# Layer-0 attention: all eight heads formed on the vector engine, with the separate scalar/GpSimd path for the last head taken out

A Trainium2 kernel in raw Bass, reviewed for correctness before it was run.

## The reference

~~~python
import numpy as np
import jax
import jax.numpy as jnp
def _softmax(x, axis=-1):
    return jax.nn.softmax(x, axis=axis)
def _gelu(x):
    return jax.nn.gelu(x, approximate=True)
def _silu(x):
    return jax.nn.silu(x)
def _sigmoid(x):
    return jax.nn.sigmoid(x)
def _layernorm(x, axis=-1, eps=1e-5):
    m = jnp.mean(x, axis=axis, keepdims=True)
    v = jnp.var(x, axis=axis, keepdims=True)
    return (x - m) / jnp.sqrt(v + eps)
def _scatter_add(tgt, idx, src, axis=0):
    return tgt.at[idx].add(src)
def _segment_sum(src, seg, n):
    return jax.ops.segment_sum(src, seg, n)
kernel_name = 'mk_adj_preln_d2_adj_512_b33270'
def setup_inputs(seed: int = 0):
    np.random.seed(seed)
    _w = jnp.asarray
    def _rec_inputs():
        import jax
        import jax.numpy as jnp
        _gk = jax.random.key(seed)
        x = -0.0005207 + 1.001 * jax.random.normal(jax.random.fold_in(_gk, 1), (4096, 512), jnp.float32)
        _a = jax.random.bernoulli(jax.random.fold_in(_gk, 2), 0.00195312, (4096, 4096))
        _a = jnp.logical_or(_a, jnp.swapaxes(_a, -1, -2))
        _a = jnp.logical_or(_a, jnp.eye(4096, dtype=bool))
        _af = _a.astype(jnp.float32)
        _af = _af * jax.random.uniform(jax.random.fold_in(_gk, 3), (4096, 4096), jnp.float32, 0.05, 1e+09)
        adj = _af
        return x, adj
    x, adj = _rec_inputs()
    def _L0_gnn_setup():
        import jax, jax.numpy as jnp
        import numpy as np
        N, IN_DIM, H, D = (4096, 512, 8, 64)
        NEG = -1000000000.0
        key = jax.random.key(seed)
        k1, k2, k3, k4, k5, k6 = jax.random.split(key, 6)
        data = jax.random.normal(k1, (N, IN_DIM), dtype=jnp.float32)
        r = jax.random.uniform(k2, (N, N), dtype=jnp.float32)
        connectivity = jnp.where(r < 0.05, 0.0, NEG).astype(jnp.float32)
        lim_w = float(np.sqrt(6.0 / (IN_DIM + H * D)))
        W = jax.random.uniform(k3, (H * D, IN_DIM), jnp.float32, -lim_w, lim_w)
        b = jnp.zeros((H * D,), jnp.float32)
        lim_p = float(np.sqrt(6.0 / (H * D + 1)))
        src_proj = jax.random.uniform(k4, (1, H, D), jnp.float32, -lim_p, lim_p)
        trg_proj = jax.random.uniform(k5, (1, H, D), jnp.float32, -lim_p, lim_p)
        return {'data': data, 'connectivity': connectivity, 'W': W, 'b': b, 'src_proj': src_proj, 'trg_proj': trg_proj}
    _L0_gnn_all = _L0_gnn_setup()
    _L0_gnn_in = {k: v for k, v in _L0_gnn_all.items() if k in ('W', 'b', 'src_proj', 'trg_proj', )}
    del _L0_gnn_all
    def _L1_gnn_setup():
        import jax, jax.numpy as jnp
        import numpy as np
        N = 4096
        INPUT_DIM = 512
        KEY_DIM = 64
        OUT_DIM = 512
        N_HEADS = 8
        def _xavier_normal(key, shape, gain):
            fan_in, fan_out = (shape[-2], shape[-1])
            std = gain * (2.0 / (fan_in + fan_out)) ** 0.5
            return jax.random.normal(key, shape, dtype=jnp.float32) * std
        key = jax.random.key(seed)
        kx, ka, kk, kq, kv, ko = jax.random.split(key, 6)
        gain = 2.0 ** 0.5
        node_matrix = jax.random.normal(kx, (N, INPUT_DIM), dtype=jnp.float32)
        adjacency_matrix = jax.random.randint(ka, (N, N), 0, 2).astype(jnp.float32)
        Wks = _xavier_normal(kk, (N_HEADS, INPUT_DIM, KEY_DIM), gain)
        Wqs = _xavier_normal(kq, (N_HEADS, INPUT_DIM, KEY_DIM), gain)
        Wvs = _xavier_normal(kv, (N_HEADS, INPUT_DIM, KEY_DIM), gain)
        Wo = _xavier_normal(ko, (N_HEADS, KEY_DIM, OUT_DIM), gain)
        return {'node_matrix': node_matrix, 'adjacency_matrix': adjacency_matrix, 'Wks': Wks, 'Wqs': Wqs, 'Wvs': Wvs, 'Wo': Wo}
    _L1_gnn_all = _L1_gnn_setup()
    _L1_gnn_in = {k: v for k, v in _L1_gnn_all.items() if k in ('Wks', 'Wqs', 'Wvs', 'Wo', )}
    del _L1_gnn_all
    return {
        "x": x,
        "adj": adj,
        "L0_gnn_W": _L0_gnn_in["W"],
        "L0_gnn_b": _L0_gnn_in["b"],
        "L0_gnn_src_proj": _L0_gnn_in["src_proj"],
        "L0_gnn_trg_proj": _L0_gnn_in["trg_proj"],
        "L1_gnn_Wks": _L1_gnn_in["Wks"],
        "L1_gnn_Wqs": _L1_gnn_in["Wqs"],
        "L1_gnn_Wvs": _L1_gnn_in["Wvs"],
        "L1_gnn_Wo": _L1_gnn_in["Wo"],
    }
def reference(x, adj, L0_gnn_W, L0_gnn_b, L0_gnn_src_proj, L0_gnn_trg_proj, L1_gnn_Wks, L1_gnn_Wqs, L1_gnn_Wvs, L1_gnn_Wo):
    import jax
    import jax.numpy as jnp
    def _L0_gnn_ref(data, connectivity, W, b, src_proj, trg_proj):
        import jax, jax.numpy as jnp
        import numpy as np
        N, IN_DIM, H, D = (4096, 512, 8, 64)
        NEG = -1000000000.0
        data1 = (data @ W.T + b).reshape(N, H, D)
        src = jnp.einsum('nhd,xhd->nh', data1, src_proj)
        trg = jnp.einsum('nhd,xhd->nh', data1, trg_proj)
        e = src.T[:, :, None] + trg.T[:, None, :]
        e = jnp.where(e >= 0, e, 0.01 * e)
        e = e + connectivity[None, :, :]
        scores = jax.nn.softmax(e, axis=-1)
        out = jnp.einsum('hnm,hmd->hnd', scores, data1.transpose(1, 0, 2))
        out = out.transpose(1, 0, 2).reshape(N, H * D)
        return out
    def _L1_gnn_ref(node_matrix, adjacency_matrix, Wks, Wqs, Wvs, Wo):
        import jax, jax.numpy as jnp
        import numpy as np
        N = 4096
        INPUT_DIM = 512
        KEY_DIM = 64
        OUT_DIM = 512
        N_HEADS = 8
        def _xavier_normal(key, shape, gain):
            fan_in, fan_out = (shape[-2], shape[-1])
            std = gain * (2.0 / (fan_in + fan_out)) ** 0.5
            return jax.random.normal(key, shape, dtype=jnp.float32) * std
        n = adjacency_matrix.shape[0]
        adj = jnp.maximum(adjacency_matrix, jnp.eye(n, dtype=adjacency_matrix.dtype))
        keys = jnp.einsum('nj,hjk->hnk', node_matrix, Wks)
        queries = jnp.einsum('nj,hjk->hnk', node_matrix, Wqs)
        values = jnp.einsum('nj,hjk->hnk', node_matrix, Wvs)
        key_dim = Wks.shape[-1]
        atts = jnp.einsum('hqk,hmk->hqm', queries, keys) / key_dim ** 0.5
        atts = atts - 1e+16 * (1.0 - adj)[None, :, :]
        atts = jax.nn.softmax(atts, axis=-1)
        return jnp.einsum('hqm,hmk,hko->qo', atts, values, Wo)
    h = jnp.maximum(_layernorm(x, axis=-1), 0.0)
    x = x + _L0_gnn_ref(h, adj, L0_gnn_W, L0_gnn_b, L0_gnn_src_proj, L0_gnn_trg_proj)
    h = jnp.maximum(_layernorm(x, axis=-1), 0.0)
    x = x + _L1_gnn_ref(h, adj, L1_gnn_Wks, L1_gnn_Wqs, L1_gnn_Wvs, L1_gnn_Wo)
    return x
_drawn_inputs = setup_inputs
def setup_inputs(seed=0):
    import zlib
    import numpy as np
    out = dict(_drawn_inputs(seed))
    spreads = {'L0_gnn_b': (0.0, 0.1)}
    factors = {}
    for name, (base, spread) in spreads.items():
        noise = np.random.default_rng([zlib.crc32(name.encode()), seed]).standard_normal(out[name].shape)
        drawn = base * np.exp(spread * noise) if base else spread * noise
        out[name] = jnp.asarray(drawn.astype(out[name].dtype))
    for name, factor in factors.items():
        out[name] = (out[name] * factor).astype(out[name].dtype)
    return out
~~~

## The kernel before

This version passed the check below.

Parts that the change does not touch are left out, as marked.

~~~python
import math
from contextlib import ExitStack
import concourse.bass as bass
from concourse import mybir
F32 = mybir.dt.float32
F16 = mybir.dt.float16
BF16 = mybir.dt.bfloat16
ALU = mybir.AluOpType
ACT = mybir.ActivationFunctionType
AX = mybir.AxisListType
P = 128
N = 4096
F = 512
H = 8
D = 64
HP = H // 2
NT = N // P
KC = F // P
QB = 512
NB = N // QB
SUB = QB // P
EPS = 1e-5
G_RING = 8
P_RING = 8
DEN = 32
QUAD = P // DEN
QK_SCALE = 256.0
W_SCALE = 256.0
H_SCALE = 16.0
TERMS = ((0, 0), (0, 1), (1, 0))
C_ROW = 4096.0
CREDIT = 2 * HP * NT
T_FLOOR = -70.0
VK = 2 * D + 2
VL = D + 2
# ... lines 36 to 38 left out
def layer0_project(nc, T, DR):
    with ExitStack() as ctx:
        def sb(name, shape, dt=F32):
            return ctx.enter_context(nc.sbuf_tensor(name, shape, dt))
        def pb(name, shape, dt=F32):
            return ctx.enter_context(nc.psum_tensor(name, shape, dt))
        def sem(name):
            return ctx.enter_context(nc.semaphore("a_" + name))
# ... lines 47 to 76 left out
        setup, amp = small[:, 1, 0:KC * 2 * H], small[0:NT, 2, :]
        s_passed = sem("waits_passed")
        s_w = sem("w_in")
        s_row = [sem(f"row_in{s}") for s in range(SUB)]
# ... lines 81 to 110 left out
        def _(sp):
# ... lines 112 to 116 left out
            sp.dma_start(bcol[:, :], DR["bcol"]).then_inc(s_w, 16)
            sp.dma_start(bias[:, :], DR["b"].partition_broadcast(P)).then_inc(s_w, 16)
            sp.sem_inc(s_rank, SUB)
            with sp.Fori(0, NB) as g:
# ... lines 121 to 126 left out
        def load_x(pool, g):
            for s in range(SUB):
                wait_apart(pool, s_h, g * SUB + (s + 1), s_passed)
                pool.dma_start(xg[:, s, :], DR["x"][bass.ds(g * QB + s * P, P), :]).then_inc(s_x[s], 16)
        def in_blocks(eng, body):
# ... lines 132 to 135 left out
        def _(pool):
# ... lines 137 to 140 left out
            def weigh_v(g, s):
                pool.wait_ge(s_v, g * SUB + (s + 1 + SUB))
                rows = T["V"][:, bass.ds(g * SUB + s, 1), :, :].rearrange("p a h k -> p (a h) k")
                nc.gpsimd.tensor_tensor(rows[:, :, 0:D], rows[:, :, 0:D], w[:, s, :].unsqueeze(2).to_broadcast([P, H, D]),
                                        ALU.mult).then_inc(s_vw, 1)
            def body(g, last):
                if not last:
# ... lines 148 to 153 left out
        def _(dve):
# ... lines 155 to 159 left out
            nc.vector.scalar_tensor_tensor(out=wS[:, 1, :, :], in0=wT[:, :, :], scalar=W_SCALE, in1=wS[:, 0, :, :],
                                           op0=ALU.mult, op1=ALU.subtract).then_inc(s_ws, 1)
            dve.wait_ge(s_wh, 2)
            nc.vector.scalar_tensor_tensor(out=wpjS[:, 1, :, :], in0=wpj[:, :, :], scalar=W_SCALE, in1=wpjS[:, 0, :, :],
                                           op0=ALU.mult, op1=ALU.subtract).then_inc(s_ws, 1)
            def bn(g, s):
                dve.wait_ge(s_x[s], g * 16 + 16)
                nc.vector.bn_stats(stats[:, s, :], xg[:, s, :]).then_inc(s_chain, 1)
            def aggregate(g):
                wait_apart(dve, s_chain, g * (SUB + 1) + SUB, s_passed)
                for s in range(SUB):
                    nc.vector.bn_aggr(mv[:, s, :], stats[:, s, :]).then_inc(s_mv, 1)
            def norm(g):
# ... lines 173 to 175 left out
                nc.vector.scalar_tensor_tensor(out=nmr[:, :], in0=mv[:, :, 0], scalar=-1.0, in1=rstd[:, :],
                                               op0=ALU.mult, op1=ALU.mult).then_inc(s_norm, 1)
            def rank(g, s):
                dve.wait_ge(s_row[s], g * 16 + 16)
                nc.vector.reduce_max(T["amax"][:, bass.ds(g * SUB + s, 1)], rows[s][:, :], AX.X).then_inc(s_rank, 1)
            def store_v(g, s):
                dve.wait_ge(s_vp, g * SUB + (s + 1))
                rows = T["V"][:, bass.ds(g * SUB + s, 1), :, :].rearrange("p a h k -> p (a h) k")
                nc.vector.scalar_tensor_tensor(out=rows[:, :, 0:D], in0=vp[s][:, :].rearrange("p (h k) -> p h k", h=H),
                                               scalar=1.0 / (W_SCALE * H_SCALE),
                                               in1=bias[:, :].rearrange("p (h k) -> p h k", h=H),
                                               op0=ALU.mult, op1=ALU.add).then_inc(s_v, 1)
            def clamp_t(g):
                dve.wait_ge(s_tq, g + 1)
                dve.wait_ge(s_wv, g * 4 + 4)
                nc.vector.tensor_scalar(tc[:, :, :], tq[:, :, H:2 * H], T_FLOOR, None, ALU.max).then_inc(s_tc, 1)
                dve.wait_ge(s_tc, g * 2 + 1)
                nc.vector.scalar_tensor_tensor(out=tz[:, :, :], in0=tq[:, :, H:2 * H], scalar=1.0 / 99.0, in1=tc[:, :, :],
                                               op0=ALU.mult, op1=ALU.add).then_inc(s_tc, 1)
            for s in range(SUB):
                bn(0, s)
            aggregate(0)
            norm(0)
            def body(g, last):
                for c in range(KC):
                    dve.wait_ge(s_hTh, g * KC + (c + 1))
                    nc.vector.scalar_tensor_tensor(out=hT[:, 1, c, :], in0=tp[c % 2][:, :], scalar=H_SCALE, in1=hT[:, 0, c, :],
                                                   op0=ALU.mult, op1=ALU.subtract).then_inc(s_hT, 1)
                rank(g, 0)
                if not last:
# ... lines 206 to 222 left out
        def _(act):
# ... lines 224 to 230 left out
            def root(g):
                act.wait_ge(s_mv, g * SUB + SUB)
                nc.scalar.activation(std[:, :], mv[:, :, 1], ACT.Sqrt, bias=eps[:, :]).then_inc(s_std, 1)
            def relu(g):
                act.wait_ge(s_norm, g + 1)
# ... lines 236 to 240 left out
            def body(g, last):
# ... lines 242 to 248 left out
                act.wait_ge(s_st, g + 1)
                nc.scalar.activation(r_sb[:, :], st[0:H, :], ACT.Exp, scale=0.99).then_inc(s_r, 1)
                act.wait_ge(s_r, g + 1)
                act.dma_start(DR["r"][:, bass.ds(g * QB, QB)], r_sb[:, :]).then_inc(s_rout, 16)
                act.wait_ge(s_tc, g * 2 + 2)
                nc.scalar.activation(T["u"][:, bass.ds(g * SUB, SUB), :], tc[:, :, :], ACT.Exp, scale=-0.99).then_inc(s_wv, 1)
                act.wait_ge(s_vw, g * SUB + 1)
                nc.scalar.activation(w[:, :, :], tz[:, :, :], ACT.Exp, scale=0.99).then_inc(s_wv, 1)
                heads = T["V"][:, bass.ds(g * SUB, SUB), :, :].rearrange("p s (i x) k -> p s i x k", x=2)
                by_x = tz[:, :, :].rearrange("p s (i x) -> p s i x", x=2)
                for x in range(2):
                    nc.scalar.activation(heads[:, :, :, x, D + x], by_x[:, :, :, x], ACT.Exp, scale=0.99).then_inc(s_wv, 1)
                if not last:
                    root(g + 1)
# ... lines 263 to 266 left out
        def _(pe):
# ... lines 268 to 281 left out
            def body(g, last):
# ... lines 283 to 296 left out
                for s in range(SUB):
# ... lines 298 to 303 left out
                    if s == 1:
                        wait_apart(pe, s_st, g + 1, s_passed)
                        for u in range(SUB):
                            mm = nc.tensor.transpose(tq[:, u, :], st[:, u * P:(u + 1) * P], T["identf"][0:2 * H, 0:2 * H])
                        mm.then_inc(s_tq, 1)
            in_blocks(pe, body)
            pe.wait_ge(s_rank, SUB + NT)
            nc.tensor.transpose(amp, T["amax"][:, :], T["identf"][:, :]).then_inc(s_amp, 1)
def layer0_attention(nc, T, DR):
    PAIR = 2
    LOADS = NT // PAIR
    STAGES = 4
    A_RING = 2
    P_STEPS = 2
    LIFTED = 1
    HV = H - LIFTED
    SHIFT_AHEAD = 3
    BANKS = HP + 1
    COPY_STEP, STORE_LOAD = 1, 9
    TURN_STEPS = (3, 5, 7, 9, 11)
    FIN_LAG = 2
    D_RING, MB_RING = 4, 3
    SIGN_AHEAD, MASK_LAG = 2, 3
    DIAG_LOAD, DIAG_MAX, DIAG_SUB, DIAG_SIGN, DIAG_STORE = 6, 18, 20, 24, 5
    USES = [(LOADS + MB_RING - 1 - i) // MB_RING for i in range(MB_RING)]
    with ExitStack() as ctx:
        def sb(name, shape, dt=F32):
            return ctx.enter_context(nc.sbuf_tensor(name, shape, dt))
        def pb(name, shape, dt=F32):
            return ctx.enter_context(nc.psum_tensor(name, shape, dt))
        def sem(name):
            return ctx.enter_context(nc.semaphore("b_" + name))
        R = sb("b_R", [P, 2, H, QB])
        am = sb("b_am", [P, 2, QB])
        stage = sb("b_stage", [P, STAGES, PAIR, QB])
        PT = sb("b_P", [P, P_STEPS, H, QB])
        AS = sb("b_AS", [P, P_STEPS, QB])
        G = sb("b_G", [P, P_STEPS, LIFTED, QB])
        nu = sb("b_nu", [P, NT, LIFTED])
        oT = sb("b_oT", [P, BANKS, QB])
        rden = sb("b_rden", [P, SUB, HP, 2])
        o = sb("b_o", [P, 2, SUB, P])
        xg = sb("b_xg", [P, SUB, F])
        rm = sb("b_rm", [P, QB])
        D2 = sb("b_D2", [P, D_RING, QB])
        MB = sb("b_MB", [P, MB_RING, PAIR, QB], BF16)
        dg = sb("b_dg", [P, SUB, P])
        MD = sb("b_MD", [P, SUB, P], BF16)
        acc = [pb(f"b_acc{i}", [P, QB]) for i in range(HP)]
        den = pb("b_den", [P, QB])
        A = [pb(f"b_A{i}", [P, QB]) for i in range(A_RING)]
        turned = pb("b_turned", [P, QB])
        banks = [*acc, den]
        s_passed = sem("waits_passed")
        s_zero = sem("den_zeroed")
        s_am = [sem(f"amax_in{i}") for i in range(2)]
        s_R = [sem(f"r_in{i}") for i in range(2)]
        s_stage = [sem(f"adj_in{i}") for i in range(STAGES)]
        s_sub = sem("adj_shifted")
        s_exp = sem("adj_exp")
        s_expS = sem("adj_exp_sbuf")
        s_nu = sem("u_negated")
        s_gap = sem("r_over_u")
        s_G = sem("max_of_r_and_u")
        s_P = sem("p_by_vector")
        s_Pp = sem("p_by_gpsimd")
        s_used = sem("p_used")
        s_copy = sem("acc_copied")
        s_turn = sem("acc_transposed")
        s_rd = sem("den_inverted")
        s_o = sem("o_scaled")
        s_fin = sem("x1_part_done")
        s_x = sem("x_in")
        s_rm = sem("row_limit")
        s_d2 = sem("adj_less_limit")
        s_sign = sem("mask_tiles")
        s_mt = [sem(f"mask_stored{i}") for i in range(MB_RING)]
        s_dg = sem("diagonals_in")
# ... lines 382 to 394 left out
        def _(sp):
            def load_r(nb, par):
                sp.dma_start(am[:, par, :], DR["amax"][bass.ds(nb * QB, QB)].partition_broadcast(P)).then_inc(s_am[par], 16)
                for h in range(H):
                    sp.dma_start(R[:, par, h, :], DR["r"][h, bass.ds(nb * QB, QB)].partition_broadcast(P)).then_inc(s_R[par], 16)
            def load_a(nb, k):
                src = DR["adjT"][k * PAIR * P:(k + 1) * PAIR * P, bass.ds(nb * QB, QB)]
                sp.dma_start(stage[:, k % STAGES, :, :], src.rearrange("(m p) n -> p m n", p=P)).then_inc(s_stage[k % STAGES], 16)
            def store_mask(nb, j):
                wait_apart(sp, s_sign, nb * NT + (PAIR * j + PAIR), s_passed)
                sp.dma_start(DR["mt"][bass.ds(nb * P, P), j * PAIR * QB:(j + 1) * PAIR * QB],
                             MB[:, j % MB_RING, :, :].rearrange("p m n -> p (m n)")).then_inc(s_mt[j % MB_RING], 16)
# ... lines 407 to 410 left out
            def store_diagonals(nb):
                for i in range(MB_RING):
                    wait_apart(sp, s_mt[i], nb * (16 * USES[i]) + 16 * USES[i], s_passed)
                wait_apart(sp, s_dsign, nb + 1, s_passed)
                for s in range(SUB):
                    sp.dma_start(DR["mt"][bass.ds(nb * P, P), bass.ds(nb * (SUB * QB) + (s * QB + s * P), P)],
                                 MD[:, s, :]).then_inc(s_md, 16)
            def store(nb):
                wait_apart(sp, s_fin, nb * HP + 2 * HP, s_passed)
                sp.dma_start(DR["x1"][bass.ds(nb * QB, QB), :].rearrange("(s p) f -> p s f", p=P), xg[:, :, :]).then_inc(s_out, 16)
                wait_apart(sp, s_out, nb * 16 + 16, s_passed)
            load_r(0, 0)
            def body(nb, half, par, first, last):
                for k in range(LOADS):
                    if not (first and k < STAGES):
                        wait_apart(sp, s_exp, nb * NT + (PAIR * (k - STAGES) + PAIR), s_passed)
                        wait_apart(sp, s_expS, nb * NT + (PAIR * (k - STAGES) + PAIR), s_passed)
                    load_a(nb, k)
                    if k >= MASK_LAG:
                        store_mask(nb, k - MASK_LAG)
                    elif not first:
                        store_mask(nb - 1, LOADS + k - MASK_LAG)
                    if k == DIAG_STORE and not first:
                        store_diagonals(nb - 1)
                    if k == DIAG_LOAD:
                        if not first:
                            wait_apart(sp, s_dsign, nb + 0, s_passed)
                        load_diagonals(nb)
                    if k == STAGES and not last:
                        if not first:
                            wait_apart(sp, s_sub, nb * NT, s_passed)
                            wait_apart(sp, s_P, nb * (NT * HV), s_passed)
                            wait_apart(sp, s_gap, nb * (NT * LIFTED), s_passed)
                        load_r(nb + 1, 1 - par)
                    if k == STORE_LOAD:
                        if not first:
                            store(nb - 1)
                        sp.dma_start(xg[:, :, :], DR["x"][bass.ds(nb * QB, QB), :].rearrange("(s p) f -> p s f", p=P)).then_inc(s_x, 16)
            each_block(sp, body)
            for j in range(LOADS - MASK_LAG, LOADS):
                store_mask(NB - 1, j)
            store_diagonals(NB - 1)
            store(NB - 1)
            sp.wait_ge(s_md, 16 * SUB * NB)
        @block.gpsimd
        def _(pool):
            pool.sem_inc(s_fin, HP)
            def limit(nb, half, par):
                wait_apart(pool, s_am[par], half * 16 + 16, s_passed)
                nc.gpsimd.tensor_scalar(rm[:, :], am[:, par, :], 1.0, None, ALU.max).then_inc(s_rm, 1)
            limit(0, 0, 0)
            def shift_adj(nb, half, par, m):
                if m == 0:
                    pool.wait_ge(s_am[par], half * 16 + 16)
                if m % PAIR == 0:
                    k = m // PAIR
                    pool.wait_ge(s_stage[k % STAGES], nb * (16 * LOADS // STAGES) + 16 * (k // STAGES + 1))
                tile = stage[:, m // PAIR % STAGES, m % PAIR, :]
                if m == 0:
                    pool.wait_ge(s_rm, nb + 1)
                if not (isinstance(nb, int) and nb == 0 and m < D_RING):
                    pool.wait_ge(s_sign, nb * NT + (m - D_RING + 1))
                nc.gpsimd.tensor_tensor(D2[:, m % D_RING, :], tile, rm[:, :], ALU.subtract).then_inc(s_d2, 1)
                nc.gpsimd.tensor_tensor(tile, tile, am[:, par, :], ALU.subtract).then_inc(s_sub, 1)
            def add_o(nb, hp):
                if hp == 0:
                    pool.wait_ge(s_x, nb * 16 + 16)
                pool.wait_ge(s_o, nb * HP + (hp + 2))
                cols = slice(hp * P, (hp + 1) * P)
                nc.gpsimd.tensor_tensor(xg[:, :, cols], xg[:, :, cols], o[:, hp % 2, :, :], ALU.add).then_inc(s_fin, 1)
            def mask_lifted(nb, m, first):
                pool.wait_ge(s_expS, nb * NT + (m + 1))
                if not (first and m < P_STEPS):
                    pool.wait_ge(s_used, nb * NT + (m - P_STEPS + 1))
                for i in range(LIFTED):
                    pool.wait_ge(s_G, nb * (NT * LIFTED) + (m * LIFTED + i + 1))
                    nc.gpsimd.tensor_tensor(PT[:, m % P_STEPS, HV + i, :], G[:, m % P_STEPS, i, :], AS[:, m % P_STEPS, :],
                                            ALU.mult).then_inc(s_Pp, 1)
            def body(nb, half, par, first, last):
                for m in range(NT):
                    if m == 0:
                        for ahead in range(SHIFT_AHEAD):
                            shift_adj(nb, half, par, ahead)
                    if m + SHIFT_AHEAD < NT:
                        shift_adj(nb, half, par, m + SHIFT_AHEAD)
                    mask_lifted(nb, m, first)
                    if m == DIAG_SUB:
                        pool.wait_ge(s_dmax, nb + 1)
                        nc.gpsimd.tensor_tensor(dg[:, :, :], dg[:, :, :], rm[:, :].rearrange("p (s n) -> p s n", s=SUB),
                                                ALU.subtract).then_inc(s_dsub, 1)
                    if m == NT - 2 and not last:
                        limit(nb + 1, half + par, 1 - par)
                    if not first and m - FIN_LAG - 1 in TURN_STEPS[1:]:
                        add_o(nb - 1, TURN_STEPS[1:].index(m - FIN_LAG - 1))
            each_block(pool, body)
            for hp in range(HP):
                add_o(NB - 1, hp)
        @block.scalar
        def _(act):
            act.wait_ge(s_nu, 1)
            def exp_adj(nb, m, first):
                act.wait_ge(s_sub, nb * NT + (m + 1))
                if not (first and m < A_RING):
                    act.wait_ge(s_P, nb * (NT * HV) + (m - A_RING + 1) * HV)
                tile = stage[:, m // PAIR % STAGES, m % PAIR, :]
                nc.scalar.activation(A[m % A_RING][:, :], tile, ACT.Exp).then_inc(s_exp, 1)
                if not (first and m < P_STEPS):
                    act.wait_ge(s_Pp, nb * (NT * LIFTED) + (m - P_STEPS + 1) * LIFTED)
                nc.scalar.activation(AS[:, m % P_STEPS, :], tile, ACT.Exp).then_inc(s_expS, 1)
            def max_lifted(nb, half, par, m):
                if m == 0:
                    act.wait_ge(s_R[par], half * (16 * H) + 16 * H)
                for i in range(LIFTED):
                    nc.scalar.activation(G[:, m % P_STEPS, i, :], R[:, par, HV + i, :], ACT.Relu,
                                         bias=nu[:, m, i:i + 1]).then_inc(s_gap, 1)
                for i in range(LIFTED):
                    act.wait_ge(s_gap, nb * (NT * LIFTED) + (m * LIFTED + i + 1))
                    nc.scalar.activation(G[:, m % P_STEPS, i, :], G[:, m % P_STEPS, i, :], ACT.Identity,
                                         bias=T["u"][:, m, HV + i:HV + i + 1]).then_inc(s_G, 1)
            def sign(nb, m, first):
                j = m // PAIR
                act.wait_ge(s_d2, nb * NT + (m + 1))
                if m % PAIR == 0 and not (first and j < MB_RING):
                    act.wait_ge(s_mt[j % MB_RING], nb * (16 * USES[j % MB_RING]) + 16 * (j // MB_RING))
                nc.scalar.activation(MB[:, j % MB_RING, m % PAIR, :], D2[:, m % D_RING, :], ACT.Sign).then_inc(s_sign, 1)
            def copy_acc(nb, b):
                if b == 0:
                    act.wait_ge(s_used, nb * NT + NT)
                    act.wait_ge(s_turn, nb * BANKS + BANKS)
                nc.scalar.activation(oT[:, b, :], banks[b][:, :], ACT.Copy).then_inc(s_copy, 1)
            def body(nb, half, par, first, last):
                for m in range(NT):
                    exp_adj(nb, m, first)
                    max_lifted(nb, half, par, m)
                    if m == 0:
                        for ahead in range(SIGN_AHEAD):
                            sign(nb, ahead, first)
                    if m + SIGN_AHEAD < NT:
                        sign(nb, m + SIGN_AHEAD, first)
                    if m == DIAG_SIGN:
                        act.wait_ge(s_dsub, nb + 1)
                        if not first:
                            act.wait_ge(s_md, nb * (16 * SUB))
                        nc.scalar.activation(MD[:, :, :], dg[:, :, :], ACT.Sign).then_inc(s_dsign, 1)
                    if m == COPY_STEP and not first:
                        for b in range(BANKS):
                            copy_acc(nb - 1, b)
            each_block(act, body)
            for b in range(BANKS):
                copy_acc(NB - 1, b)
        @block.vector
        def _(dve):
            nc.vector.memset(den[:, :], 0.0).then_inc(s_zero, 1)
            dve.sem_inc(s_o, 1)
            nc.vector.tensor_scalar(nu[:, :, :], T["u"][:, :, HV:H], -1.0, None, ALU.mult).then_inc(s_nu, 1)
            def finish(nb, b):
                dve.wait_ge(s_turn, nb * BANKS + (b + 1 + BANKS))
                if b == 0:
                    view = turned[:, :].rearrange("p (s i j) -> p s i j", s=SUB, i=HP)
                    nc.vector.reciprocal(rden[:, :, :, :], view[:, :, :, 0:2]).then_inc(s_rd, 1)
                    return
                hp = b - 1
                dve.wait_ge(s_fin, nb * HP + (hp + 3))
                dve.wait_ge(s_rd, nb + 1)
                nc.vector.tensor_tensor(o[:, hp % 2, :, :].rearrange("p s (x d) -> p s x d", x=2),
                                        turned[:, :].rearrange("p (s x d) -> p s x d", s=SUB, x=2),
                                        rden[:, :, hp, :].unsqueeze(3).to_broadcast([P, SUB, 2, D]), ALU.mult).then_inc(s_o, 1)
            def body(nb, half, par, first, last):
                for m in range(NT):
                    if m == 0:
                        dve.wait_ge(s_R[par], half * (16 * H) + 16 * H)
                    dve.wait_ge(s_exp, nb * NT + (m + 1))
                    if not (first and m < P_STEPS):
                        dve.wait_ge(s_used, nb * NT + (m - P_STEPS + 1))
                    for h in range(HV):
                        nc.vector.scalar_tensor_tensor(out=PT[:, m % P_STEPS, h, :], in0=R[:, par, h, :],
                                                       scalar=T["u"][:, m, h:h + 1], in1=A[m % A_RING][:, :],
                                                       op0=ALU.max, op1=ALU.mult).then_inc(s_P, 1)
                    if m == DIAG_MAX:
                        dve.wait_ge(s_dg, nb * (16 * SUB) + 16 * SUB)
# ... lines 591 to 598 left out
        def _(pe):
            pe.wait_ge(s_zero, 1)
            pe.sem_inc(s_turn, BANKS)
            def turn(nb, b):
                pe.wait_ge(s_copy, nb * BANKS + BANKS)
                if b == 1:
                    pe.wait_ge(s_rd, nb + 1)
                else:
                    pe.wait_ge(s_o, nb * HP + (b if b else 1))
                for s in range(SUB):
                    mm = nc.tensor.transpose(turned[:, s * P:(s + 1) * P], oT[:, (b - 1) % BANKS, s * P:(s + 1) * P], T["identf"][:, :])
                mm.then_inc(s_turn, 1)
            def body(nb, half, par, first, last):
                for m in range(NT):
                    for h in range(H):
                        if m == 0 and h % 2 == 0 and not first:
                            pe.wait_ge(s_copy, nb * BANKS + (h // 2 + 1 - BANKS))
                        if h < HV:
                            pe.wait_ge(s_P, nb * (NT * HV) + (m * HV + h + 1))
                        else:
                            pe.wait_ge(s_Pp, nb * (NT * LIFTED) + (m * LIFTED + h - HV + 1))
                        x = h % 2
                        nc.tensor.matmul(acc[h // 2][x * D:(x + 1) * D, :], T["V"][:, m, h, 0:D], PT[:, m % P_STEPS, h, :],
                                         start=(m == 0), stop=(m == NT - 1))
                    if m == 0 and not first:
                        pe.wait_ge(s_copy, nb * BANKS)
                    for x in range(2):
                        for i in range(HP):
                            h = 2 * i + x
                            mm = nc.tensor.matmul(den[i * DEN:i * DEN + 2, :], T["V"][:, m, h, D:D + 2], PT[:, m % P_STEPS, h, :],
                                                  start=(m == 0 and x == 0), stop=(m == NT - 1 and x == 1),
                                                  tile_position=(0, i * DEN))
                    mm.then_inc(s_used, 1)
                    if not first and m in TURN_STEPS:
                        turn(nb - 1, TURN_STEPS.index(m))
# ... lines 634 to 636 left out
def layer1_project(nc, T, DR):
    RING = 4
    UNSCALE = QK_SCALE / (W_SCALE * H_SCALE)
    PAIRS = 2 * HP
    with ExitStack() as ctx:
        def sb(name, shape, dt=F32):
            return ctx.enter_context(nc.sbuf_tensor(name, shape, dt))
        def pb(name, shape, dt=F32):
            return ctx.enter_context(nc.psum_tensor(name, shape, dt))
        def sem(name):
            return ctx.enter_context(nc.semaphore("c_" + name))
# ... lines 648 to 650 left out
        W = [sb(f"c_w{x}", [P, KC, F]) for x in "qkv"]
        WS = [sb(f"c_w{x}S", [P, 2, KC, F], F16) for x in "qkv"]
# ... lines 653 to 663 left out
        vp = [pb(f"c_vp{i}", [P, F]) for i in range(2)]
        s_passed = sem("waits_passed")
        s_w = sem("w_in")
        s_x = [sem(f"x_in{s}") for s in range(SUB)]
# ... lines 668 to 689 left out
        def _(sp):
# ... lines 691 to 695 left out
            with sp.Fori(0, NB) as g:
                for j in range(PAIRS):
                    sp.wait_ge(s_lo, g * PAIRS + (j + 1))
                    row, i, to = (j % HP) * P, j % RING, "qk"[j // HP]
                    for half, tile in (("h", hi), ("l", lo)):
                        sp.dma_start(DR[to + half][row:row + P, bass.ds(g * QB, QB)], tile[:, i, :]).then_inc(s_qout[i], 16)
                for s in range(SUB):
                    sp.wait_ge(s_v, g * SUB + (s + 3))
# ... lines 704 to 713 left out
        def _(pool):
# ... lines 715 to 719 left out
            with pool.Fori(0, NB) as g:
                for s in range(SUB):
                    wait_apart(pool, s_h, g * SUB + (s + 1), s_passed)
                    pool.dma_start(xg[:, s, :], DR["x1"][bass.ds(g * QB + s * P, P), :]).then_inc(s_x[s], 16)
        @block.vector
        def _(dve):
# ... lines 726 to 728 left out
            def aggregate(g):
                wait_apart(dve, s_chain, g * (SUB + 1) + SUB, s_passed)
                for s in range(SUB):
                    nc.vector.bn_aggr(mv[:, s, :], stats[:, s, :]).then_inc(s_mv, 1)
            def norm(g):
# ... lines 734 to 736 left out
                nc.vector.scalar_tensor_tensor(out=nmr[:, :], in0=mv[:, :, 0], scalar=-1.0, in1=rstd[:, :],
                                               op0=ALU.mult, op1=ALU.mult).then_inc(s_norm, 1)
            for s in range(SUB):
                bn(0, s)
            aggregate(0)
            norm(0)
            for i in range(3):
                dve.wait_ge(s_wh, i + 1)
                nc.vector.scalar_tensor_tensor(out=WS[i][:, 1, :, :], in0=W[i][:, :, :], scalar=W_SCALE, in1=WS[i][:, 0, :, :],
                                               op0=ALU.mult, op1=ALU.subtract).then_inc(s_ws, 1)
            def body(g, last):
                for c in range(KC):
                    dve.wait_ge(s_hTh, g * KC + (c + 1))
                    nc.vector.scalar_tensor_tensor(out=hT[:, 1, c, :], in0=tp[c][:, :], scalar=H_SCALE, in1=hT[:, 0, c, :],
                                                   op0=ALU.mult, op1=ALU.subtract).then_inc(s_hT, 1)
                for j in range(PAIRS):
                    dve.wait_ge(s_hi, g * PAIRS + (j + 1))
                    nc.vector.scalar_tensor_tensor(out=lo[:, j % RING, :], in0=qp[j % 2][:, :], scalar=UNSCALE,
                                                   in1=hi[:, j % RING, :], op0=ALU.mult, op1=ALU.subtract).then_inc(s_lo, 1)
                    if not last and j < SUB:
                        bn(g + 1, j)
# ... lines 758 to 768 left out
        def _(act):
            act.wait_ge(s_eps, 1)
            act.wait_ge(s_vset, 2)
            def root(g):
                act.wait_ge(s_mv, g * SUB + SUB)
                nc.scalar.activation(std[:, :], mv[:, :, 1], ACT.Sqrt, bias=eps[:, :]).then_inc(s_std, 1)
            def relu(g, s):
                if s == 0:
# ... lines 777 to 835 left out
def layer1_attention(nc, T, DR):
    TILES = 2 * HP * NT
    PAIR = 2 * NT
    STEPS = HP * NT
    LAG = 2
    F_RING, H_RING = 4, 8
    H_STEPS = H_RING // 2
    GROUPS = 4
    PER = NT // GROUPS
    MC = N // QB
    GUARDS = 2 * SUB * MC
    CW = 1024
    CH = N // CW
    CHUNKS = SUB * CH
    M1_USES = HP + SUB
    ROW_OPS = CH + 1
    MASK_OPS = 2 + SUB * ROW_OPS
    FIRST_G, LAST_G = 5, 28
    CROW_STEP = 30
    S_RING = 3
    K = D + 1
    COPY_STEP, NORM_STEP, TURN_STEP, BACK_STEP, WO_STEP, STORE_STEP = LAG, 3, 5, 7, 11, 28
    EXP_SCALE = 1.0 / (QK_SCALE * QK_SCALE * D ** 0.5)
    P_SHIFT = math.log(4096.0) / EXP_SCALE
    MASK_FLOOR = -32768.0 / EXP_SCALE
# ... lines 861 to 864 left out
    FIRST_C = (HP - 2) * NT + 12
    CHUNK_STEPS = [FIRST_C + 5 * ci // 2 for ci in range(CHUNKS)]
    SETUP_STEP, DIAG_STEP = FIRST_C - 1, FIRST_C - 9
    S_USES = [(CHUNKS + S_RING - 1 - i) // S_RING for i in range(S_RING)]
    POOL_SLOTS = (0, 1, 2, 3)
    PER_RING = (F_RING - len(POOL_SLOTS), len(POOL_SLOTS))
    SPLITS = tuple(n * TILES // F_RING for n in PER_RING)
# ... lines 872 to 875 left out
    with ExitStack() as ctx:
        def sb(name, shape, dt=F32):
            return ctx.enter_context(nc.sbuf_tensor(name, shape, dt))
        def pb(name, shape, dt=F32):
            return ctx.enter_context(nc.psum_tensor(name, shape, dt))
        def sem(name):
            return ctx.enter_context(nc.semaphore("d_" + name))
        KA = sb("d_KA", [P, 2, 2, N], F16)
        KB = sb("d_KB", [P, 2, N], F16)
        V = sb("d_V", [P, NT, 2, VK], F16)
        QA = sb("d_QA", [P, 2, 2, QB], F16)
        QL = sb("d_QL", [P, 2, 2, QB], F16)
        MR = sb("d_MR", [P, SUB, N], BF16)
        MT = sb("d_MT", [P, NT, QB], BF16)
# ... lines 890 to 892 left out
        PF = sb("d_PF", [P, F_RING, QB])
        PH = sb("d_PH", [P, H_RING, QB], F16)
        PL = sb("d_PL", [P, H_RING, QB], F16)
# ... lines 896 to 911 left out
        misc1 = pb("d_misc1", [P, QB])
        s_passed = sem("waits_passed")
        s_const = sem("const_in")
        s_set = sem("constants_set")
# ... lines 916 to 948 left out
        def load_q(sp, par, hp, nb):
            for x in range(2):
                row = (2 * hp + x) * D
                for half in range(2):
                    sp.dma_start(QA[half * D:(half + 1) * D, par, x, :], DR["qh"][row:row + D, bass.ds(nb * QB, QB)]).then_inc(s_Q[par], 16)
                sp.dma_start(QL[0:D, par, x, :], DR["ql"][row:row + D, bass.ds(nb * QB, QB)]).then_inc(s_Q[par], 16)
        def load_kb(sp, hp, i):
# ... lines 956 to 978 left out
        def _(sp):
# ... lines 980 to 993 left out
            def store(nb):
                wait_apart(sp, s_m1, nb * M1_USES + (M1_USES + 1), s_passed)
                sp.dma_start(DR["out"][bass.ds(nb * QB, QB), :].rearrange("(s p) f -> p s f", p=P), xr[:, :, :]).then_inc(s_out, 16)
                wait_apart(sp, s_out, nb * 16 + 16, s_passed)
            def body(nb, first):
                for hp in range(HP):
                    nxt, par = (hp + 1) % HP, (hp + 1) % 2
                    for mb in range(NT):
                        step = hp * NT + mb
                        if mb == 0:
                            wait_apart(sp, s_S, nb * TILES + (hp * PAIR + CREDIT), s_passed)
                            load_q(sp, par, nxt, nb if hp < HP - 1 else (nb + 1) % NB)
                            load_ka(sp, par, nxt)
                        if mb % PER == PER - 1:
                            sp.wait_ge(s_S, nb * TILES + (hp * PAIR + 2 * (mb + 1) + CREDIT))
                            load_kb(sp, nxt, mb // PER)
                            if hp == HP - 1:
                                load_mt(sp, (nb + 1) % NB, mb // PER)
                        if mb % PER == LAG:
                            i = (mb // PER - 1) % GROUPS
                            if not (first and step < PER):
                                sp.wait_ge(s_used, nb * STEPS + (step - LAG + H_STEPS))
                                load_v(sp, nxt if mb > PER else hp, i)
                        if step == DIAG_STEP:
# ... lines 1018 to 1324 left out
def build(nc, DR):
    with ExitStack() as ctx:
        def sb(name, shape, dt=F32):
            return ctx.enter_context(nc.sbuf_tensor(name, shape, dt))
        T = {
# ... lines 1330 to 1332 left out
        with ExitStack() as layer0:
            def sb0(name, shape, dt=F32):
                return layer0.enter_context(nc.sbuf_tensor(name, shape, dt))
# ... lines 1336 to 1341 left out
_SCRATCH = [("amax", (N,), F32), ("r", (H, N), F32), ("x1", (N, F), F32), ("mt", (NB * P, NT * QB), BF16), ("v1", (HP, N, 2 * VK), F16),
            ("qh", (F, N), F16), ("ql", (F, N), F16), ("kh", (F, N), F16), ("kl", (F, N), F16)]
def kernel(**inputs):
# ... lines 1345 to 1362 left out
    DR = {k[3:]: nc.dram_tensor(k, v.shape, mybir.dt.from_np(v.dtype), kind="ExternalInput").ap() for k, v in arrays.items()}
    DR |= {k: nc.dram_tensor(f"scratch_{k}", shape, dt, kind="Internal").ap() for k, shape, dt in _SCRATCH}
    DR["out"] = nc.dram_tensor("out_dram", (N, F), F32, kind="ExternalOutput").ap()
# ... lines 1366 to 1368 left out
~~~

## The change

The layer-0 attention previously formed seven heads' probabilities on VectorE with one fused max-and-multiply, and the eighth by two ScalarE activations plus a GpSimd multiply against an SBUF copy of the exponentials. This version sets `HV = H`, so VectorE forms all eight heads with the same fused instruction from the PSUM tile `A`. The buffers `AS`, `G` and `nu`, their five semaphores and every wait on them are removed. ScalarE now does one Exp per step instead of two, and GpSimd keeps the shifts, the mask differences and the residual adds.

~~~diff
--- before.py
+++ after.py
@@ -314,10 +314,9 @@
     LOADS = NT // PAIR
     STAGES = 4
     A_RING = 2
     P_STEPS = 2
-    LIFTED = 1
-    HV = H - LIFTED
+    HV = H
     SHIFT_AHEAD = 3
     BANKS = HP + 1
     COPY_STEP, STORE_LOAD = 1, 9
     TURN_STEPS = (3, 5, 7, 9, 11)
@@ -336,11 +335,8 @@
         R = sb("b_R", [P, 2, H, QB])
         am = sb("b_am", [P, 2, QB])
         stage = sb("b_stage", [P, STAGES, PAIR, QB])
         PT = sb("b_P", [P, P_STEPS, H, QB])
-        AS = sb("b_AS", [P, P_STEPS, QB])
-        G = sb("b_G", [P, P_STEPS, LIFTED, QB])
-        nu = sb("b_nu", [P, NT, LIFTED])
         oT = sb("b_oT", [P, BANKS, QB])
         rden = sb("b_rden", [P, SUB, HP, 2])
         o = sb("b_o", [P, 2, SUB, P])
         xg = sb("b_xg", [P, SUB, F])
@@ -360,14 +356,9 @@
         s_R = [sem(f"r_in{i}") for i in range(2)]
         s_stage = [sem(f"adj_in{i}") for i in range(STAGES)]
         s_sub = sem("adj_shifted")
         s_exp = sem("adj_exp")
-        s_expS = sem("adj_exp_sbuf")
-        s_nu = sem("u_negated")
-        s_gap = sem("r_over_u")
-        s_G = sem("max_of_r_and_u")
         s_P = sem("p_by_vector")
-        s_Pp = sem("p_by_gpsimd")
         s_used = sem("p_used")
         s_copy = sem("acc_copied")
         s_turn = sem("acc_transposed")
         s_rd = sem("den_inverted")
@@ -423,9 +414,8 @@
             def body(nb, half, par, first, last):
                 for k in range(LOADS):
                     if not (first and k < STAGES):
                         wait_apart(sp, s_exp, nb * NT + (PAIR * (k - STAGES) + PAIR), s_passed)
-                        wait_apart(sp, s_expS, nb * NT + (PAIR * (k - STAGES) + PAIR), s_passed)
                     load_a(nb, k)
                     if k >= MASK_LAG:
                         store_mask(nb, k - MASK_LAG)
                     elif not first:
@@ -439,9 +429,8 @@
                     if k == STAGES and not last:
                         if not first:
                             wait_apart(sp, s_sub, nb * NT, s_passed)
                             wait_apart(sp, s_P, nb * (NT * HV), s_passed)
-                            wait_apart(sp, s_gap, nb * (NT * LIFTED), s_passed)
                         load_r(nb + 1, 1 - par)
                     if k == STORE_LOAD:
                         if not first:
                             store(nb - 1)
@@ -477,24 +466,15 @@
                     pool.wait_ge(s_x, nb * 16 + 16)
                 pool.wait_ge(s_o, nb * HP + (hp + 2))
                 cols = slice(hp * P, (hp + 1) * P)
                 nc.gpsimd.tensor_tensor(xg[:, :, cols], xg[:, :, cols], o[:, hp % 2, :, :], ALU.add).then_inc(s_fin, 1)
-            def mask_lifted(nb, m, first):
-                pool.wait_ge(s_expS, nb * NT + (m + 1))
-                if not (first and m < P_STEPS):
-                    pool.wait_ge(s_used, nb * NT + (m - P_STEPS + 1))
-                for i in range(LIFTED):
-                    pool.wait_ge(s_G, nb * (NT * LIFTED) + (m * LIFTED + i + 1))
-                    nc.gpsimd.tensor_tensor(PT[:, m % P_STEPS, HV + i, :], G[:, m % P_STEPS, i, :], AS[:, m % P_STEPS, :],
-                                            ALU.mult).then_inc(s_Pp, 1)
             def body(nb, half, par, first, last):
                 for m in range(NT):
                     if m == 0:
                         for ahead in range(SHIFT_AHEAD):
                             shift_adj(nb, half, par, ahead)
                     if m + SHIFT_AHEAD < NT:
                         shift_adj(nb, half, par, m + SHIFT_AHEAD)
-                    mask_lifted(nb, m, first)
                     if m == DIAG_SUB:
                         pool.wait_ge(s_dmax, nb + 1)
                         nc.gpsimd.tensor_tensor(dg[:, :, :], dg[:, :, :], rm[:, :].rearrange("p (s n) -> p s n", s=SUB),
                                                 ALU.subtract).then_inc(s_dsub, 1)
@@ -506,28 +486,14 @@
             for hp in range(HP):
                 add_o(NB - 1, hp)
         @block.scalar
         def _(act):
-            act.wait_ge(s_nu, 1)
             def exp_adj(nb, m, first):
                 act.wait_ge(s_sub, nb * NT + (m + 1))
                 if not (first and m < A_RING):
                     act.wait_ge(s_P, nb * (NT * HV) + (m - A_RING + 1) * HV)
                 tile = stage[:, m // PAIR % STAGES, m % PAIR, :]
                 nc.scalar.activation(A[m % A_RING][:, :], tile, ACT.Exp).then_inc(s_exp, 1)
-                if not (first and m < P_STEPS):
-                    act.wait_ge(s_Pp, nb * (NT * LIFTED) + (m - P_STEPS + 1) * LIFTED)
-                nc.scalar.activation(AS[:, m % P_STEPS, :], tile, ACT.Exp).then_inc(s_expS, 1)
-            def max_lifted(nb, half, par, m):
-                if m == 0:
-                    act.wait_ge(s_R[par], half * (16 * H) + 16 * H)
-                for i in range(LIFTED):
-                    nc.scalar.activation(G[:, m % P_STEPS, i, :], R[:, par, HV + i, :], ACT.Relu,
-                                         bias=nu[:, m, i:i + 1]).then_inc(s_gap, 1)
-                for i in range(LIFTED):
-                    act.wait_ge(s_gap, nb * (NT * LIFTED) + (m * LIFTED + i + 1))
-                    nc.scalar.activation(G[:, m % P_STEPS, i, :], G[:, m % P_STEPS, i, :], ACT.Identity,
-                                         bias=T["u"][:, m, HV + i:HV + i + 1]).then_inc(s_G, 1)
             def sign(nb, m, first):
                 j = m // PAIR
                 act.wait_ge(s_d2, nb * NT + (m + 1))
                 if m % PAIR == 0 and not (first and j < MB_RING):
@@ -540,9 +506,8 @@
                 nc.scalar.activation(oT[:, b, :], banks[b][:, :], ACT.Copy).then_inc(s_copy, 1)
             def body(nb, half, par, first, last):
                 for m in range(NT):
                     exp_adj(nb, m, first)
-                    max_lifted(nb, half, par, m)
                     if m == 0:
                         for ahead in range(SIGN_AHEAD):
                             sign(nb, ahead, first)
                     if m + SIGN_AHEAD < NT:
@@ -561,9 +526,8 @@
         @block.vector
         def _(dve):
             nc.vector.memset(den[:, :], 0.0).then_inc(s_zero, 1)
             dve.sem_inc(s_o, 1)
-            nc.vector.tensor_scalar(nu[:, :, :], T["u"][:, :, HV:H], -1.0, None, ALU.mult).then_inc(s_nu, 1)
             def finish(nb, b):
                 dve.wait_ge(s_turn, nb * BANKS + (b + 1 + BANKS))
                 if b == 0:
                     view = turned[:, :].rearrange("p (s i j) -> p s i j", s=SUB, i=HP)
@@ -612,12 +576,9 @@
                 for m in range(NT):
                     for h in range(H):
                         if m == 0 and h % 2 == 0 and not first:
                             pe.wait_ge(s_copy, nb * BANKS + (h // 2 + 1 - BANKS))
-                        if h < HV:
-                            pe.wait_ge(s_P, nb * (NT * HV) + (m * HV + h + 1))
-                        else:
-                            pe.wait_ge(s_Pp, nb * (NT * LIFTED) + (m * LIFTED + h - HV + 1))
+                        pe.wait_ge(s_P, nb * (NT * HV) + (m * HV + h + 1))
                         x = h % 2
                         nc.tensor.matmul(acc[h // 2][x * D:(x + 1) * D, :], T["V"][:, m, h, 0:D], PT[:, m % P_STEPS, h, :],
                                          start=(m == 0), stop=(m == NT - 1))
                     if m == 0 and not first:
~~~

## The check

The check is the build for the chip, then a run in the instruction-level simulator with its race detector on. The run must end, and the outputs must be finite and agree with the reference within bounds. The ways it can end:

A. it passes
B. a data race: two accesses to the same memory (SBUF, PSUM or DRAM) that nothing orders, a PSUM bank conflict among them
C. a semaphore race: a wait that different increments can meet, or an increment or clear that is not ordered with a wait and can change what the wait sees
D. deadlock or hang: instructions wait on each other for ever, whether the build finds the cycle, the simulator stops, or the run times out
E. NaN or inf turns up in an output or on the way
F. wrong values: finite, but they differ from the reference by more than the check allows
G. a read of memory that was never written or still holds another tile's data, or an access out of bounds
H. the build refuses the kernel: no space, an operand or instruction that the hardware rules do not allow, or a check of the builder such as low-precision accumulation
I. the chip stops the program with an error

## The review, before the run

The main risk in a removal like this is that a deleted wait also ordered something else. Each buffer is checked below against the waits that remain.

**P tiles (`PT`).** DVE is now the only writer, for h = 0..7. It is guarded by `dve.wait_ge(s_used, nb * NT + (m - P_STEPS + 1))`. PE reads each head after `pe.wait_ge(s_P, nb * (NT * HV) + (m * HV + h + 1))`. Each step makes 8 increments and each block 256, so block nb starts at 256·nb. The last wait is 2048, equal to the total. The layer-1 counter `s_S` is already waited on above that, so the size is nothing new.

**`A` in PSUM.** ACT waits for `(m - A_RING + 1) * HV`, that is 8(m-1) within the block. All eight reads of step m-2 are then done before its bank is rewritten. DVE may be reading the other bank at that time. Safe.

**`stage`.** With `s_expS` gone, a slot is reloaded after `s_exp` alone. The only ScalarE read of the tile is now the Exp that increments `s_exp`, and it waited on `s_sub`. GpSimd's read into `D2` comes before that subtraction in program order. It is also covered by SP's earlier `store_mask(k - 4)` wait, through `s_sign` and `s_d2`.

**`R` and `am`.** ACT no longer reads `R`, so `s_gap` has nothing left to protect. DVE's reads are covered by `s_P` at `nb * (NT * HV)`, and GpSimd's reads of `am` by `s_sub` at `nb * NT`. The waits on `s_R` and `s_am` are passed before the next loads increment those semaphores.

**GpSimd without `mask_lifted`.** This place deserves the least trust, because the removed waits held GpSimd back.
- `D2` is still bounded by `s_sign`, at ring depth 4.
- Tiles are still bounded by `s_stage`, and `dg` by `s_dmax`.
- `xg` and `o` are still bounded by `s_x` and `s_o`.
- `rm` is rewritten by `limit(nb + 1, ...)` at m = 30. The last D2 subtraction of the block was issued at m = 28 and the `dg` subtraction at m = 24, both on the same engine. What remains is a same-engine write after read, like the existing pair that reads `tile` into `D2` and then overwrites `tile` with no wait between, which passed.
- The next read of `rm` still has `pool.wait_ge(s_rm, nb + 1)`.

**ScalarE.** The wait on `s_nu` only guarded `nu`. The remaining operations keep `s_sub`, `s_d2`, `s_mt`, `s_dsub`, `s_md`, `s_used` and `s_turn`.

**Deadlock.** Only waits and their producers were removed, so no new cross-engine edge appears except head 7 moving to `s_P`. Two tight places:
- SP at k = 9 waits for `add_o(nb-1, 3)` at GpSimd m = 14. That sits behind `shift_adj(17)`, which needs load 8, already issued. It also needs sign 13, which ACT issues at m = 11.
- PE at m = 0 waits for ACT's copies at m = 1. Those sit behind `exp_adj(1)`, whose `s_P` wait needs only the previous block's 256·nb products.

No cycle.

**Leftover names.** No shown line after the change uses `LIFTED`, `AS`, `G`, `nu`, `s_Pp`, `s_expS`, `s_gap`, `s_G` or `s_nu`. The omitted lines sit around the semaphore list, the diagonal loads and the loop tails, and have no evident need of them.

**Hardware rules and space.** The eighth instruction has the same form as the other seven: `R` in SBUF, a per-partition scalar `u`, and one PSUM tensor input. The Trainium skill's PSUM page allows VectorE one PSUM tensor input, and this has one. SBUF use shrinks, and PSUM is unchanged.

**Numerics.** Head 7 becomes max(r, u)·A directly, without the rounding of relu(r-u)+u. The denominator matmuls read the same `PT`, so both stay consistent. Every element PE reads is written, since h covers 0..7.

Chances: A 94%, B 2%, C 1%, D 1%, E 0.3%, F 0.7%, G 0.3%, H 0.5%, I 0.2%.

Forecast: A

## The result

The version failed with a data race.

~~~text
RaceCondition: Single-core race (core 0)
WRITE(b_rm) without proper synchronization with prior op READ(b_rm) which is Pool instruction #143, but this WRITE is only synchronized with Pool instructions through #135.
Prior Instruction I-2015 :  PL TensorTensor wait:S[b_mask_tiles]>=28 out=[dt.float32@b_D2_set+1536:[[2048, 128], [1, 512]]] in=[dt.float32@b_stage_set+3584:[[4096, 128], [1, 512]], dt.float32@b_rm_set:[[512, 128], [1, 512]]] op=AluOpType.subtract  update:S[b_adj_less_limit]++1
Current Instruction I-2019 :  PL TensorScalarPtr out=[dt.float32@b_rm_set:[[512, 128], [1, 512]]] in=[dt.float32@b_am_set+512:[[1024, 128], [1, 512]], 1] op0=AluOpType.max reverse0=False op1=AluOpType.bypass reverse1=False apply_transpose=False is_tensor_scalar_addr=False is_scalar_tensor_tensor=False is_tensor_tensor_scan=False negate_second_output=False  update:S[b_row_limit]++1
~~~

## The repair

A later version passed the same check. Against the failing version:

~~~diff
--- before.py
+++ after.py
@@ -440,18 +440,21 @@
                 store_mask(NB - 1, j)
             store_diagonals(NB - 1)
             store(NB - 1)
             sp.wait_ge(s_md, 16 * SUB * NB)
         @block.gpsimd
         def _(pool):
             pool.sem_inc(s_fin, HP)
             def limit(nb, half, par):
                 wait_apart(pool, s_am[par], half * 16 + 16, s_passed)
+                if not isinstance(nb, int) or nb:
+                    wait_apart(pool, s_d2, nb * NT, s_passed)
+                    wait_apart(pool, s_dsub, nb, s_passed)
                 nc.gpsimd.tensor_scalar(rm[:, :], am[:, par, :], 1.0, None, ALU.max).then_inc(s_rm, 1)
             limit(0, 0, 0)
             def shift_adj(nb, half, par, m):
                 if m == 0:
                     pool.wait_ge(s_am[par], half * 16 + 16)
                 if m % PAIR == 0:
                     k = m // PAIR
                     pool.wait_ge(s_stage[k % STAGES], nb * (16 * LOADS // STAGES) + 16 * (k // STAGES + 1))
                 tile = stage[:, m // PAIR % STAGES, m % PAIR, :]
~~~

## Why

The buffer is `rm`, the row limit. GpSimd writes it in `limit` and reads it in two places: the subtraction into `D2`, and the subtraction on `dg`. The next block's limit overwrites it at `if m == NT - 2 and not last:`, which is m = 30.

The instructions can be identified. `shift_adj(m)` waits for `nb * NT + (m - D_RING + 1)` sign tiles. With nb = 0 and m = 31 that is 28, the `wait:S[b_mask_tiles]>=28` of I-2015. Slot 31 % 4 = 3 gives `b_D2_set+1536`. Stage slot 15 % 4 = 3, pair half 1, gives `b_stage_set+3584`. So I-2015 is the first block's last D2 subtraction, issued at body step m = 28. I-2019 reads `b_am_set+512`, the other half of `am`: it is `limit(nb + 1, half + par, 1 - par)`.

After the change, nothing between them tells GpSimd that I-2015 has finished. GpSimd's last wait on `s_sign` is for 28. That shows sign 27 is done, and sign 27 waited for `s_d2` at 28, so tile 27's D2 subtraction is known complete. Tiles 28 to 31 are not. The wait on `s_am` concerns a DMA issued at load 4 and adds nothing later.

Before the change the edge existed, indirectly. At m = 30 `mask_lifted(nb, m, first)` ran before `limit`, and its first line was `pool.wait_ge(s_expS, nb * NT + (m + 1))`, for 31. That count comes from ScalarE's `exp_adj` of step 30. One step earlier, at m = 29, ScalarE had issued `sign(nb, m + SIGN_AHEAD, first)`, that is sign 31, behind `act.wait_ge(s_d2, nb * NT + (m + 1))` for 32. So GpSimd could not pass the `s_expS` wait until all 32 D2 reads of `rm` were complete. The `s_G` wait carried the same order. Removing `mask_lifted` removed both.

The repair puts the edge inside `limit`. The line `wait_apart(pool, s_d2, nb * NT, s_passed)` is called with the next block's number, so it waits for all D2 subtractions of the blocks already done. It covers exactly the read named. This is a cure for the missing order: GpSimd waits on completion increments of its own earlier reads. The guard `if not isinstance(nb, int) or nb:` only skips block 0, where no earlier read exists.

The second added line, `wait_apart(pool, s_dsub, nb, s_passed)`, orders the `dg` read. That read already appears ordered: ScalarE waits for `s_dsub` at m = 24 and issues sign 27 at m = 25, which GpSimd waits for. No run of a version with the `s_d2` line alone is shown.

Two things are not settled. The text does not say which instruction #135 is, and separate waits may or may not be numbered. It is also not shown why the checker accepts `nc.gpsimd.tensor_tensor(tile, tile, am[:, par, :], ALU.subtract)` directly after a read of the same `tile`, and refuses this pair.

## On a chip

Probably only the checker objects, though no chip run is shown. The Trainium skill's page "GPSIMD Engine Reference" says each Q7 core finishes its own 16 partitions of one instruction before starting the next, and here the read and the write of `rm` use the same partitions. If the order did fail, the last mask differences of a block would use the next block's limit.

## The review in hindsight

The review found the right place and then closed it wrongly: "What remains is a same-engine write after read, like the existing pair that reads `tile` into `D2` and then overwrites `tile` with no wait between, which passed." It took one accepted pair as proof that the checker orders every same-engine write after read. No line stated such a rule.

It also wrote that "the removed waits held GpSimd back", but tested the survivors only against the buffers they plainly guard. For `rm` it listed where the reads were issued (m = 28, and m = 24 for the `dg` read, which is in fact at `DIAG_SUB`, m = 20), not which wait proved them complete.

The code showed the lost order. The old `pool.wait_ge(s_expS, nb * NT + (m + 1))` at m = 30 stood just before `limit`. Following it back through ScalarE's order reaches `act.wait_ge(s_d2, nb * NT + (m + 1))` at 32. After the change the strongest remaining wait was `s_sign` at 28, four tiles short of the last read. That count was reason to give B more than 2%.

## What to carry to other kernels

When a stage is deleted, follow each removed wait back through the signalling engine's program order and list what it proved complete, including work of the waiting engine itself. Then, for every buffer that is rewritten later, find the surviving wait that covers its last read, with numbers. In this checker, being on one engine in program order did not suffice for this write after a read. One accepted pair elsewhere in the kernel does not show that another will be accepted.
